# A change to a kernel

A Trainium2 kernel in raw Bass. Each change is traced through the code before it is run; then its result is given, and at the end why.

## The inputs

From the reference program:

~~~python
kernel_name = 'mk_conv_attn_hybrid_d2_conv_nhwc512_r4_12e8d4'
~~~

The reference program's inputs, by name, type and shape:

~~~text
x: float32 [8, 16, 16, 128]
L0_conv_Wf: float32 [128, 16]
L0_conv_bf: float32 [16]
L0_conv_Wg: float32 [128, 16]
L0_conv_bg: float32 [16]
L0_conv_Wh: float32 [128, 16]
L0_conv_bh: float32 [16]
L0_conv_Wv: float32 [16, 128]
L0_conv_bv: float32 [128]
L0_conv_gamma: float32 []
L1_attn_v: float32 [128, 1]
L1_attn_W1: float32 [128, 128]
L1_attn_W2: float32 [128, 128]
L1_attn_W3: float32 [128, 128]
L1_ffn_Wr: float32 [8, 128]
L1_ffn_br: float32 [8]
L1_ffn_W1: float32 [8, 128, 256]
L1_ffn_b1: float32 [8, 256]
L1_ffn_W2: float32 [8, 256, 128]
L1_ffn_b2: float32 [8, 128]
~~~

## The kernel

This version passes the check below. Parts that the changes do not touch are left out, as marked.

~~~python
from contextlib import ExitStack
import numpy as np
import concourse.bass as bass
from concourse import mybir
F32 = mybir.dt.float32
BF16 = mybir.dt.bfloat16
F16 = mybir.dt.float16
I32 = mybir.dt.int32
U32 = mybir.dt.uint32
ALU = mybir.AluOpType
ACT = mybir.ActivationFunctionType
AX_X = mybir.AxisListType.X
P = 128
B = 8
S = 256
D = 128
DH = 16
WIN = 5
OLD = WIN - 1
HALF = S // P
TS = 16
TILES = S // TS
E = 8
HID = 256
# ... lines 25 to 36 stand in the diff
    a = np.exp(np.log(1e-8) + NODE_H * np.arange(NODES)).astype(np.float32)
    h = np.float32(NODE_H)
    return a, h, float(np.sum(float(h) * np.tanh(a.astype(np.float64))))
def shape_constants():
# ... lines 41 to 52 stand in the diff
    x_tok_dram = x.rearrange("b h w c -> b (h w) c").rearrange("b (u p) c -> p (b u) c", p=P)
    out_dram = out.rearrange("b h w c -> b (h w) c")
    with ExitStack() as ctx:
        def sb(name, shape, dt=F32):
            return ctx.enter_context(nc.sbuf_tensor(name, shape, dt))
        def pair(name, shape, dt=F32):
            return [sb(f"{name}{i}", shape, dt) for i in range(2)]
        def sem(name):
            return ctx.enter_context(nc.semaphore(name))
        bank = [ctx.enter_context(nc.psum_tensor(f"bank{i}", [P, 512], F32)) for i in range(8)]
        cst = sb("cst", [P, 2 * P + 1 + E + W4])
        ident = cst[:, 0:P]
        fold_w = cst[:, P:2 * P]
        half_nodes = cst[0:NODES, 2 * P:2 * P + 1]
        iota8 = cst[:, 2 * P + 1:2 * P + 1 + E]
        g_init = cst[:, 2 * P + 1 + E:]
        w1 = sb("w1", [P, D])
        w2 = sb("w2", [P, D])
        w3 = sb("w3", [P, D])
        w13 = sb("w13", [P, D])
# ... lines 73 to 84 stand in the diff
        bhc = sb("bhc", [DH, 1])
        gam = sb("gam", [DH, 1])
        wv = sb("wv", [DH, P])
        bvc = sb("bvc", [P, 1])
        wr_rows = sb("wr_rows", [E, D])
        wrT = sb("wrT", [P, E])
        brb = sb("brb", [P, E])
        f1 = sb("f1", [P, E, HID])
        f2 = sb("f2", [P, UNITS, D])
        b1_rows = sb("b1_rows", [UNITS, P])
        b1T = sb("b1T", [P, UNITS])
        b2s = sb("b2s", [E, D])
        neghalf = sb("neghalf", [P, HALF])
        x_tok = sb("x_tok", [P, B * HALF, D])
        xT = sb("xT", [P, B, S])
# ... lines 100 to 116 left out
        hp = [sb(f"hp{i}", [P, S + WIN, B], F16) for i in range(2)]
        hst = pair("hst", [P, STG])
        hpst = [pair(f"hpst{i}_", [P, STG], F16) for i in range(2)]
        Tf = pair("Tf", [P, W5])
        Tp = [pair(f"Tp{i}_", [P, W5], F16) for i in range(2)]
        th = pair("th", [P, W5, 2])
        GF = pair("GF", [P, W4])
        Z = pair("Z", [NODES, W4])
        DE = pair("DE", [P, W5, 2])
        CC = pair("CC", [P, W5 + B, 2])
        Rp = [pair(f"Rp{i}_", [P, B], F16) for i in range(2)]
        yh = sb("yh", [P, B])
        ybuf = pair("ybuf", [P, TS, B])
        t2T = sb("t2T", [P, B, TS])
        acc = pair("acc", [P, D])
        mst = sb("mst", [P, 6])
        mmv = sb("mmv", [P, 2])
        mve = sb("mve", [P, 1])
        mrs = sb("mrs", [P, 1])
        xn = sb("xn", [P, D])
        xnT = [pair(f"xnT{i}_", [P, P], F16) for i in range(2)]
        lg = sb("lg", [P, E])
        top = sb("top", [P, 8])
        topi = sb("topi", [P, 8], U32)
        topf = sb("topf", [P, 8])
        mask0 = sb("mask0", [P, E])
        mask = sb("mask", [P, E])
# ... lines 144 to 153 stand in the diff
        psA = bank[0:2]
        psS = bank[2:4]
        psH = bank[4]
        psO = bank[5:7]
        psT = bank[7]
        ld_cst, ld_x, ld_w, ld_attn, ld_ffn = (sem(n) for n in ("ld_cst", "ld_x", "ld_w", "ld_attn", "ld_ffn"))
        prep = sem("prep")
        pads, init = sem("pads"), sem("init")
        xt_ps, xt_sb, xt_sb_act, fg_ps, fg_sb, hh_ps, hh_sb = (sem(n) for n in ("xt_ps", "xt_sb", "xt_sb_act", "fg_ps", "fg_sb", "hh_ps", "hh_sb"))
        wt_ps, wt_sb = sem("wt_ps"), sem("wt_sb")
        sc_ps, mx_done, exp_done, rs_done, pn_done = (sem(n) for n in ("sc_ps", "mx_done", "exp_done", "rs_done", "pn_done"))
        pt_ps, pt_sb, cx_ps, cx_sb, o_ps, t1_done = (sem(n) for n in ("pt_ps", "pt_sb", "cx_ps", "cx_sb", "o_ps", "t1_done"))
        tk_ps, bst_done, bmv_done, bve_done, brs_done, bnm_done = (
            sem(n) for n in ("tk_ps", "bst_done", "bmv_done", "bve_done", "brs_done", "bnm_done"))
        hn_done, ht_ps, ht_done = sem("hn_done"), sem("ht_ps"), sem("ht_done")
# ... lines 169 to 171 left out
        split, fsplit = sem("split"), sem("fsplit")
        projected = sem("projected")
        t1_ready = sem("t1_ready")
        tf_ready = sem("tf_ready")
        t2_ready = sem("t2_ready")
        score_ready = sem("score_ready")
# ... lines 178 to 181 left out
        r2_ready = sem("r2_ready")
        g_ready = sem("g_ready")
        f_ready = sem("f_ready")
        y_ready = sem("y_ready")
        yh_ready = sem("yh_ready")
        c_ready = sem("c_ready")
        d_ready = sem("d_ready")
        e_ready = sem("e_ready")
        t2_done, tok_ps, copied, stats, aggr, ve_done, rstd_done, xn_done, xn_ps, xnT_done, xnT2_done, lg_ps = (
            sem(n) for n in ("t2_done", "tok_ps", "copied", "stats", "aggr", "ve_done", "rstd_done", "xn_done",
                             "xn_ps", "xnT_done", "xnT2_done", "lg_ps"))
        lg_done, top_done, topi_done, topf_done, m0_done, mask_done, dl_done, ul_done, rl_done, r2_done, el_done = (
            sem(n) for n in ("lg_done", "top_done", "topi_done", "topf_done", "m0_done", "mask_done", "dl_done",
                             "ul_done", "rl_done", "r2_done", "el_done"))
        es_done, ers_done, comb_done, ct_ps, ct_done, b2_ps, b2_done = (
            sem(n) for n in ("es_done", "ers_done", "comb_done", "ct_ps", "ct_done", "b2_ps", "b2_done"))
# ... lines 198 to 204 stand in the diff
        def in5(ap):
            return ap.rearrange("p (w b) -> p w b", b=B)
        def over_tiles(eng, tile):
            for k in range(2):
                tile(k, TS * k, TS, True)
            with eng.Fori(0, (TILES - 2) // 2) as p:
                base = p * (2 * TS)
# ... lines 212 to 218 stand in the diff
            has, has2 = j >= 0 and not last, j2 >= 0
            unit = expert = None
            if i >= LEAD and has:
                unit = (j % 2, jb, i - LEAD)
            if i < LEAD and has2:
                unit = (j2 % 2, jb2, i - LEAD + UNITS)
            if i >= ACC_LAG and (i - ACC_LAG) % 2 == 0 and has:
                expert = (j % 2, jb, (i - ACC_LAG) // 2)
            if i < ACC_LAG and (i - ACC_LAG) % 2 == 0 and has2 and (i + TS - ACC_LAG) // 2 < E:
                expert = (j2 % 2, jb2, (i + TS - ACC_LAG) // 2)
            return ((j % 2, jb) if has else None), unit, expert
        @block.sync
        def _(sp):
            sp.dma_start(cst[:, :], consts).then_inc(ld_cst, 16)
            sp.dma_start(x_tok[:, :, :], x_tok_dram).then_inc(ld_x, 16)
            for dst, src in ((w1[:, :], W1), (w2[:, :], W2), (w3[:, :], W3), (vcol[:, :], v)):
                sp.dma_start(dst, src).then_inc(ld_w, 16)
            sp.dma_start(f1[:, :, :], F1.rearrange("e d h -> d e h")).then_inc(ld_ffn, 16)
# ... lines 237 to 240 left out
            staged = [(hT, hst, hst_loaded)] + [(hp[i], hpst[i], hpst_loaded[i]) for i in range(2)]
            for k in range(2):
                for src, dst, done in staged:
                    if k:
                        sp.wait_ge(done, 16)
                    sp.dma_start(dst[k][:, :], src[:, TS * k:TS * k + TS + WIN, :].rearrange("p t b -> p (t b)")
                                 ).then_inc(done, 16)
            def load(m, base):
                at = (base + TS) * B
                sp.wait_ge(th_ready, base + 1)
                for src, dst, done in staged:
                    flat = src[:, :, :].rearrange("p t b -> p (t b)")
                    sp.dma_start(dst[(m + 1) % 2][:, :], flat[:, bass.ds(at, STG)]).then_inc(done, 16)
            def store(j, base):
                end = base + TS
                sp.wait_ge(acc_done, end)
                sp.wait_ge(b2_done, end)
                sp.dma_start(out_dram[:, bass.ds(base, TS), :], acc[j % 2][:, :]).then_inc(stored, 16)
            load(1, TS)
            with sp.Fori(0, (TILES - 4) // 2) as p:
                base = p * (2 * TS)
                for m in (2, 3):
                    load(m, base + m * TS)
                    store(m - 2, base + (m - 2) * TS)
            load(TILES - 2, (TILES - 2) * TS)
            for j in range(TILES - 4, TILES):
                store(j, j * TS)
            sp.wait_ge(stored, (TILES + 1) * TS)
        @block.gpsimd
        def _(pool):
            for t in [hT] + hp:
                pool.memset(t[:, S:S + WIN, :], 0.0).then_inc(pads, 1)
            pool.memset(neghalf[:, :], -0.5).then_inc(pads, 1)
            pool.memset(acc[1][:, :], 0.0).then_inc(stored, TS)
            pool.wait_ge(pads, 4)
# ... lines 276 to 289 stand in the diff
                    jb = early[1]
                    pool.wait_ge(ve_done, jb + TS)
                    pool.tensor_tensor(mrs[:, :], mve[:, :], neghalf[:, 0:1], ALU.pow).then_inc(rstd_done, TS)
            over_tiles(pool, tile)
        @block.scalar
        def _(act):
            act.dma_start(wfg[:, 0:DH], Wf).then_inc(ld_attn, 16)
            act.dma_start(wfg[:, 32:32 + DH], Wg).then_inc(ld_attn, 16)
            act.dma_start(wh[:, :], Wh).then_inc(ld_attn, 16)
            act.dma_start(wv[:, :], Wv).then_inc(ld_attn, 16)
            act.dma_start(bfg[0:DH, :], bf.rearrange("(p o) -> p o", o=1)).then_inc(ld_attn, 16)
            act.dma_start(bfg[32:32 + DH, :], bg.rearrange("(p o) -> p o", o=1)).then_inc(ld_attn, 16)
            act.dma_start(bhc[:, :], bh.rearrange("(p o) -> p o", o=1)).then_inc(ld_attn, 16)
            act.dma_start(bvc[:, :], bv.rearrange("(p o) -> p o", o=1)).then_inc(ld_attn, 16)
            act.dma_start(gam[:, :], gamma.partition_broadcast(DH)).then_inc(ld_attn, 16)
            act.dma_start(brb[:, :], br.partition_broadcast(P)).then_inc(ld_ffn, 16)
# ... lines 306 to 308 left out
            for g in (1, 3):
                act.wait_ge(xt_ps, g + 1)
                act.copy(xT[:, 2 * g:2 * g + 2, :].rearrange("p b s -> p (b s)"), bank[g % 2][:, :]).then_inc(xt_sb_act, 1)
            act.wait_ge(hh_ps, 1)
            act.copy(hh[:, :, :].rearrange("p i d -> p (i d)"), bank[4][:, 0:B * HALF * DH]).then_inc(hh_sb, 1)
            def exp_rows(b):
# ... lines 315 to 317 left out
                for u in range(HALF):
                    act.activation(prob[b % 2][:, u, :], bank[b % 2][:, u * S:(u + 1) * S], ACT.Exp,
                                   bias=nmax[b % 2][:, u:u + 1], accum_out=esum[b % 2][:, u:u + 1]).then_inc(exp_done, 1)
            def copy_probT(b):
# ... lines 322 to 324 left out
                act.copy(probT[b % 2][:, :, :].rearrange("p j n -> p (j n)"), bank[2 + b % 2][:, :]).then_inc(pt_sb, 1)
            def normalise(b):
# ... lines 327 to 329 left out
                    act.wait_ge(ht_ps, b - 1)
                for u in range(HALF):
                    act.activation(hn[b % 2][:, u, :], bank[6][:, u * P:(u + 1) * P], ACT.Identity,
                                   bias=bnm[b % 2][:, u:u + 1], scale=brs[b % 2][:, u:u + 1]).then_inc(hn_done, 1)
            def copy_hT(b):
                act.wait_ge(ht_ps, b + 1)
                act.copy(hp[0][:, 0:S, b], bank[7][:, 0:S]).then_inc(h1_done, 1)
                act.copy(hT[:, 0:S, b], bank[7][:, 0:S]).then_inc(ht_done, 1)
            for i in range(B + 3):
                if i < B:
                    exp_rows(i)
                if 0 <= i - 1 < B:
                    copy_probT(i - 1)
                if 0 <= i - 2 < B:
                    normalise(i - 2)
# ... lines 345 to 352 stand in the diff
            tanh_of_item(1)
            act.wait_ge(z_ready, 1)
            act.activation(GF[1][0:NODES, :], Z[1][:, :], ACT.Tanh, bias=half_nodes, scale=half_nodes).then_inc(f_ready, 1)
            def tile(k, base, steps, chain):
                for i in range(steps):
                    first = k == 0 and i == 0
                    n = base + i
                    p = (i - 1) % 2
                    early, unit, _ = experts_step(k, base, i, k > TILES)
# ... lines 362 to 383 stand in the diff
            over_tiles(act, tile)
        @block.tensor
        def _(pe):
            pe.wait_ge(ld_cst, 16)
            pe.wait_ge(ld_x, 16)
            for g in range(4):
                if g >= 2:
                    pe.wait_ge((xt_sb, xt_sb_act)[g % 2], 1)
                for c in range(4):
                    mm = pe.transpose(bank[g % 2][:, c * P:(c + 1) * P], x_tok[:, 4 * g + c, :], ident)
                mm.then_inc(xt_ps, 1)
            pe.wait_ge(xt_sb, 2)
            pe.wait_ge(xt_sb_act, 2)
            pe.wait_ge(ld_attn, 16 * 9)
# ... lines 398 to 408 left out
            pe.transpose(bank[5][:, 0:E], wr_rows[:, :], ident[0:E, 0:E])
# ... lines 410 to 455 left out
                for u in range(HALF):
                    mm = pe.transpose(bank[7][:, u * P:(u + 1) * P], hn[b % 2][:, u, :], ident)
                mm.then_inc(ht_ps, 1)
            for i in range(B + 3):
                if i < B:
                    scores(i)
                if 0 <= i - 1 < B:
                    transpose_prob(i - 1)
                    context(i - 1)
                    project_out(i - 1)
                    transpose_t1(i - 1)
                if 0 <= i - 2 < B:
                    transpose_h(i - 2)
            for done in hpst_loaded:
# ... lines 470 to 494 stand in the diff
                    pe.transpose(psT[:, 0:P], t2T[:, :, :].rearrange("p b t -> p (b t)"), ident).then_inc(tok_ps, TS)
# ... lines 496 to 504 stand in the diff
                    mm.then_inc(lg_ps, TS)
# ... lines 506 to 512 stand in the diff
                for i in range(steps):
                    first = k == 0 and i == 0
# ... lines 515 to 537 stand in the diff
                        jp, jb, u = before
                        e, half = u // HH, u % HH
                        pe.wait_ge(gelu_done, jb + u + 1)
                        if half == 0 and not (k == 1 and e < 2):
                            pe.wait_ge(acc_done, jb + 2 * (e - 2) + 2)
                        mm = pe.matmul(psO[e % 2][:, 0:D], hid[u % 2][:, :], f2[:, u, :],
                                       start=(half == 0), stop=(half == HH - 1))
                        if half == HH - 1:
                            mm.then_inc(down_ps, 2)
                    if unit:
# ... lines 548 to 571 stand in the diff
            dve.tensor_tensor(w13[:, :], w1[:, :], w3[:, :], ALU.add).then_inc(prep, 1)
# ... lines 573 to 582 stand in the diff
            dve.tensor_copy(xT[:, 4:6, :].rearrange("p b s -> p (b s)"), bank[0][:, :]).then_inc(xt_sb, 1)
            dve.wait_ge(ld_attn, 16 * 9)
            for c in range(4):
                dve.wait_ge(fg_ps, c + 1)
                for dst, q in ((fT, 0), (gT, 32)):
                    dve.tensor_scalar(dst[:, 2 * c:2 * c + 2, :].rearrange("p b s -> p (b s)"),
                                      bank[2 + c % 2][q:q + DH, :], bfg[q:q + DH, 0:1], None, ALU.add
                                      ).then_inc(fg_sb, 1)
            dve.wait_ge(wt_ps, 1)
# ... lines 592 to 598 stand in the diff
                    dve.wait_ge(exp_done, 2 * (b - 1))
                dve.tensor_reduce(nmax[b % 2][:, :], bank[b % 2][:, :].rearrange("p (u m) -> p u m", u=HALF),
                                  AX_X, ALU.max, negate=True).then_inc(mx_done, 1)
            def normalise_prob(b):
                dve.wait_ge(exp_done, 2 * (b + 1))
                dve.reciprocal(rsum[b % 2][:, :], esum[b % 2][:, :]).then_inc(rs_done, 1)
                dve.wait_ge(rs_done, b + 1)
                for u in range(HALF):
                    ins = dve.tensor_scalar(prob[b % 2][:, u, :], prob[b % 2][:, u, :], rsum[b % 2][:, u:u + 1], None,
                                            ALU.mult)
                ins.then_inc(pn_done, 1)
            def context(b):
                dve.wait_ge(cx_ps, b + 1)
                if b >= 2:
                    dve.wait_ge(o_ps, b - 1)
                dve.tensor_scalar(ctxT[b % 2][:, :], bank[4][0:DH, 0:S], bhc[:, 0:1], gam[:, 0:1], ALU.add, ALU.mult
                                  ).then_inc(cx_sb, 1)
            def residual(b):
                dve.wait_ge(o_ps, b + 1)
                dve.scalar_tensor_tensor(t1T[:, :, b], bank[5][:, 0:S], bvc[:, 0:1], xT[:, b, :], ALU.add, ALU.add
                                         ).then_inc(t1_done, 1)
            def moments(b):
# ... lines 621 to 632 left out
                dve.tensor_scalar(bve[b % 2][:, :], bmv[b % 2][:, :, 1], EPS, None, ALU.add).then_inc(bve_done, 1)
# ... lines 634 to 636 left out
                dve.scalar_tensor_tensor(bnm[b % 2][:, :], bmv[b % 2][:, :, 0], -1.0, brs[b % 2][:, :], ALU.mult,
                                         ALU.mult).then_inc(bnm_done, 1)
            def second_part_h(b):
# ... lines 640 to 642 left out
                dve.tensor_tensor(hp[1][:, 0:S, b], bank[7][:, 0:S], hp[0][:, 0:S, b], ALU.subtract).then_inc(h2_done, 1)
# ... lines 644 to 653 left out
            for q in range(2):
                dve.memset(th[q][:, :, 0], 0.0).then_inc(init, 1)
                dve.memset(th[q][:, W4:W5, 1], 1.0).then_inc(init, 1)
                dve.memset(CC[q][:, :, :], 0.0).then_inc(init, 1)
                dve.memset(GF[q][NODES:P, :], 0.0).then_inc(init, 1)
                dve.memset(Z[q][:, :], 1.0).then_inc(z_ready if q == 1 else init, 1)
            dve.memset(Rp[0][0][:, :], 0.0).then_inc(r1_ready, 1)
            dve.memset(Rp[1][0][:, :], 0.0).then_inc(r2_ready, 1)
            dve.wait_ge(init, 9)
            dve.tensor_copy(GF[1][NODES:P, :], g_init[NODES:P, :]).then_inc(g_ready, 1)
            dve.wait_ge(tf_ready, 1)
            dve.wait_ge(t1_ready, 1)
            dve.tensor_tensor(Tp[1][1][:, :], Tf[1][:, :], Tp[0][1][:, :], ALU.subtract).then_inc(t2_ready, 1)
            dve.wait_ge(hst_loaded, 16)
            dve.tensor_copy(ybuf[0][:, 0, :], hst[0][:, 0:B]).then_inc(y_ready, 1)
            for side, ready in ((0, d_ready), (1, e_ready)):
                dve.tensor_scalar(DE[0][:, :, side].rearrange("p (w b) -> p w b", b=B), bc(hst[0][:, 0:B]), 0.5, None,
                                  ALU.mult).then_inc(ready, 1)
            def early_work(i, par, jb):
                n = jb + TS
                if i == 0:
                    dve.wait_ge(y_ready, n)
                    t1 = t1T[:, :, :].rearrange("p t b -> p (t b)")[:, bass.ds(jb * B, TS * B)]
                    dve.tensor_tensor(t2T[:, :, :].rearrange("p b t -> p t b"), in5(t1), ybuf[par][:, :, :], ALU.add
                                      ).then_inc(t2_done, TS)
# ... lines 679 to 687 stand in the diff
                    dve.wait_ge(aggr, n)
                    dve.tensor_scalar(mve[:, :], mmv[:, 1:2], EPS, None, ALU.add).then_inc(ve_done, TS)
                if i == 3:
                    dve.wait_ge(rstd_done, n)
# ... lines 692 to 726 stand in the diff
                    dve.reciprocal(ers[:, :], es[:, :]).then_inc(ers_done, TS)
                    dve.wait_ge(ers_done, n)
                    dve.wait_ge(mask_done, n)
                    dve.scalar_tensor_tensor(comb[par][:, :], el[:, :], ers[:, 0:1], mask[:, :], ALU.mult, ALU.mult
                                             ).then_inc(comb_done, TS)
# ... lines 732 to 744 stand in the diff
                    dve.wait_ge(comb_done, jb + TS)
# ... lines 746 to 752 stand in the diff
            def tile(k, base, steps, chain):
                for i in range(steps):
                    n = base + i
                    p, q = (i - 1) % 2, i % 2
                    early, _, expert = experts_step(k, base, i, k > TILES)
                    if chain and not (k == 0 and i == 0):
# ... lines 759 to 764 stand in the diff
                        mix(p, 0, B).then_inc(crit_ready, 1)
                        dve.scalar_tensor_tensor(Z[p][:, 0:W4 - B], th[p][0:NODES, B:W4, 1], -1.0,
                                                 th[p][0:NODES, B:W4, 1], ALU.mult, ALU.max).then_inc(z_ready, 1)
# ... lines 768 to 774 stand in the diff
                                                 ).then_inc(r2_ready, 1)
                        if i == 0:
                            dve.wait_ge(hst_loaded, base + TS)
                        y = ybuf[k % 2][:, i, :]
                        dve.scalar_tensor_tensor(y, attended, 0.0, hst[k % 2][:, i * B:(i + 1) * B], ALU.max, ALU.add
                                                 ).then_inc(y_ready, 1)
                        mix(p, B, W5).then_inc(c_ready, 1)
                        dve.wait_ge(y_ready, n + 1)
# ... lines 783 to 796 stand in the diff
        "L1_ffn_br", "L1_ffn_W1", "L1_ffn_b1", "L1_ffn_W2", "L1_ffn_b2"]
def kernel(**inputs):
    import numpy as _np
    import concourse.bacc as _bacc
    from concourse import mybir as _mybir
    from concourse.bass_utils import run_bass_kernel_spmd as _run
    nc = _bacc.Bacc("TRN2", target_bir_lowering=False, num_devices=1)
    arrays, args = {}, []
    for name in _INS:
        a = _np.ascontiguousarray(inputs[name])
        arrays[f"in_{name}_dram"] = a
        args.append(nc.dram_tensor(f"in_{name}_dram", a.shape, _mybir.dt.from_np(a.dtype), kind="ExternalInput").ap())
    c = shape_constants()
    arrays["shape_constants_dram"] = c
# ... lines 811 to 815 left out
~~~

## The check

Each version is built for the chip and then run in the instruction-level simulator with its race detector on. The run must end, and the outputs must be finite and agree with the reference within bounds. A version can fail by a data race, a semaphore race, a deadlock, NaN or inf, wrong values, a read of memory that it has not written, or a refusal by the build. The simulator fills memory that was never written with NaN and refuses most reads of bytes that still belong to an earlier tile.

## Change 1, to the kernel above

~~~diff
--- before.py
+++ after.py
@@ -25,12 +25,14 @@
 HH = HID // P
 UNITS = E * HH
 LEAD = 5
-ACC_LAG = 9
+ACC_LAG = 10
 W5 = WIN * B
 W4 = OLD * B
 HCOLS = (S + WIN) * B
 STG = (TS + WIN) * B
+B2_STEP = 13
 EPS = 1e-5
+WS = 64.0
 NODES = 64
 NODE_H = (np.log(22.0) - np.log(1e-8)) / (NODES - 1)
 def node_constants():
@@ -41,12 +43,12 @@
     a, h, _ = node_constants()
     c = np.zeros((P, 2 * P + 1 + E + W4), np.float32)
     c[:, 0:P] = np.eye(P)
-    c[0:NODES, P:2 * P] = h
+    c[0:NODES, P:2 * P] = h * np.float32(WS)
     c[NODES, P:2 * P] = 1.0
     c[0:NODES, 2 * P] = a / 2
     c[:, 2 * P + 1:2 * P + 1 + E] = np.arange(E)
     for j in range(OLD):
-        c[:, 2 * P + 1 + E + j * B:2 * P + 1 + E + (j + 1) * B] = -np.log(OLD - j)
+        c[:, 2 * P + 1 + E + j * B:2 * P + 1 + E + (j + 1) * B] = -np.log(OLD - j) * WS
     return c
 def build(nc, x, Wf, bf, Wg, bg, Wh, bh, Wv, bv, gamma, v, W1, W2, W3, Wr, br, F1, b1, F2, b2, consts, out):
     K0 = node_constants()[2]
@@ -73,12 +75,10 @@
         vcol = sb("vcol", [P, 1])
         vrep = sb("vrep", [P, P])
         def parts(name, n):
-            return [sb(f"{name}_{i}", [P, n], BF16) for i in range(3)]
+            return [sb(f"{name}_{i}", [P, n], F16) for i in range(2)]
         w2p, w3p, w13p, vp, nvp, wrp = (parts(n, P if n != "wrp" else E) for n in ("w2p", "w3p", "w13p", "vp", "nvp", "wrp"))
         f1p = parts("f1p", E * HID)
-        rest = sb("rest", [P, P])
-        rest_r = sb("rest_r", [P, E])
-        rest_f = sb("rest_f", [P, E * HID])
+        f1s = sb("f1s", [P, E * HID])
         wfg = sb("wfg", [P, 48])
         wh = sb("wh", [P, DH])
         bfg = sb("bfg", [48, 1])
@@ -144,10 +144,10 @@
         dl = sb("dl", [P, E])
         ul = sb("ul", [P, E])
         rl = sb("rl", [P, E])
-        r2 = sb("r2", [P, E])
         el = sb("el", [P, E])
         es = sb("es", [P, 1])
         ers = sb("ers", [P, 1])
+        r2 = sb("r2", [P, E])
         comb = pair("comb", [P, E])
         combT = sb("combT", [E, P])
         hid = pair("hid", [P, P])
@@ -198,7 +198,7 @@
         up_ps, gelu_done = sem("up_ps"), sem("gelu_done")
         down_ps, acc_done = sem("down_ps"), sem("acc_done")
         stored = sem("stored")
-        SPLITS = 4 * 4 + 3 + 4
+        SPLITS = 4 * 2 + 2 + 2
         block = ctx.enter_context(nc.Block())
         def bc(ap, n=WIN):
             return ap.unsqueeze(1).to_broadcast([P, n, B])
@@ -212,7 +212,7 @@
                 tile(2, base + 2 * TS, TS, True)
                 tile(3, base + 3 * TS, TS, True)
             tile(TILES, TS * TILES, TS, False)
-            tile(TILES + 1, TS * (TILES + 1), LEAD + ACC_LAG, False)
+            tile(TILES + 1, TS * (TILES + 1), ACC_LAG, False)
         def experts_step(k, base, i, last):
             j, jb = k - 1, base - TS
             j2, jb2 = k - 2, base - 2 * TS
@@ -276,14 +276,11 @@
             for b in range(B):
                 pool.wait_ge(bve_done, b + 1)
                 pool.tensor_tensor(brs[b % 2][:, :], bve[b % 2][:, :], neghalf[:, :], ALU.pow).then_inc(brs_done, 1)
-            whole = f1[:, :, :].rearrange("p e h -> p (e h)")
-            pool.tensor_copy(f1p[0][:, :], whole).then_inc(fsplit, 1)
+            pool.tensor_scalar(f1s[:, :], f1[:, :, :].rearrange("p e h -> p (e h)"), WS, None, ALU.mult).then_inc(fsplit, 1)
             pool.wait_ge(fsplit, 1)
-            pool.tensor_tensor(rest_f[:, :], whole, f1p[0][:, :], ALU.subtract).then_inc(fsplit, 1)
+            pool.tensor_copy(f1p[0][:, :], f1s[:, :]).then_inc(fsplit, 1)
             pool.wait_ge(fsplit, 2)
-            pool.tensor_copy(f1p[1][:, :], rest_f[:, :]).then_inc(fsplit, 1)
-            pool.wait_ge(fsplit, 3)
-            pool.tensor_tensor(f1p[2][:, :], rest_f[:, :], f1p[1][:, :], ALU.subtract).then_inc(fsplit, 1)
+            pool.tensor_tensor(f1p[1][:, :], f1s[:, :], f1p[0][:, :], ALU.subtract).then_inc(fsplit, 1)
             def tile(k, base, steps, chain):
                 early, _, _ = experts_step(k, base, 0, k > TILES)
                 if early:
@@ -345,8 +342,8 @@
                 if 0 <= i - 3 < B:
                     copy_hT(i - 3)
             def tanh_of_item(p):
-                act.activation(Tp[0][p][:, :], psA[p][:, 0:W5], ACT.Tanh).then_inc(t1_ready, 1)
-                act.activation(Tf[p][:, :], psA[p][:, 0:W5], ACT.Tanh).then_inc(tf_ready, 1)
+                act.activation(Tp[0][p][:, :], psA[p][:, 0:W5], ACT.Tanh, scale=1 / WS).then_inc(t1_ready, 1)
+                act.activation(Tf[p][:, :], psA[p][:, 0:W5], ACT.Tanh, scale=1 / WS).then_inc(tf_ready, 1)
             act.wait_ge(prep, 1)
             act.activation(ul[:, :], vrep[:, 0:E], ACT.Gelu)
             act.wait_ge(projected, 1)
@@ -362,22 +359,29 @@
                     if chain and not first:
                         act.wait_ge(projected, n + 1)
                         tanh_of_item(p)
-                    if early and i == 4:
-                        act.wait_ge(xn_ps, early[1] + TS)
-                        act.copy(xnT[0][early[0]][:, :], psT[:, 0:P]).then_inc(xnT_done, TS)
-                    if early and i == 7:
-                        act.wait_ge(dl_done, early[1] + TS)
-                        act.activation(ul[:, :], dl[:, :], ACT.Tanh, scale=0.5).then_inc(ul_done, TS)
                     _, before, _ = (experts_step(k, base, i - 1, k > TILES) if i else
                                     experts_step(k - 1, base - TS, TS - 1, k - 1 > TILES))
                     if before:
                         jp, jb, u = before
                         act.wait_ge(up_ps, jb + u + 1)
-                        act.activation(hid[u % 2][:, :], psH[:, 0:P], ACT.Gelu, bias=b1T[:, u:u + 1]
+                        act.activation(hid[u % 2][:, :], psH[:, 0:P], ACT.Gelu, bias=b1T[:, u:u + 1], scale=1 / WS
                                        ).then_inc(gelu_done, 1)
+                    if early:
+                        par, jb = early
+                        if i == 1:
+                            act.wait_ge(tok_ps, jb + TS)
+                            if k > 2:
+                                act.wait_ge(stored, jb)
+                            act.copy(acc[par][:, :], psT[:, 0:P]).then_inc(copied, TS)
+                        if i == 4:
+                            act.wait_ge(xn_ps, jb + TS)
+                            act.copy(xnT[0][par][:, :], psT[:, 0:P]).then_inc(xnT_done, TS)
+                        if i == 8:
+                            act.wait_ge(dl_done, jb + TS)
+                            act.activation(ul[:, :], dl[:, :], ACT.Tanh, scale=0.5).then_inc(ul_done, TS)
                     if chain and not first:
                         act.wait_ge(score_ready, n)
-                        act.activation(th[p][:, 0:W4, 1], psS[p][:, 0:W4], ACT.Tanh, bias=-K0 / 2, scale=0.5
+                        act.activation(th[p][:, 0:W4, 1], psS[p][:, 0:W4], ACT.Tanh, bias=-K0 / 2, scale=0.5 / WS
                                        ).then_inc(th_ready, 1)
                         act.wait_ge(z_ready, n + 1)
                         act.activation(GF[p][0:NODES, :], Z[p][:, :], ACT.Tanh, bias=half_nodes, scale=half_nodes).then_inc(f_ready, 1)
@@ -470,25 +474,16 @@
                 pe.wait_ge(done, 16)
             pe.wait_ge(exp_done, 2 * B)
             pe.wait_ge(split, SPLITS)
-            PRODUCTS = [(0, 0), (1, 0), (2, 0), (0, 1), (1, 1)]
-            def product(out, weight, data, start, stop, second=None):
-                for n, (i, j) in enumerate(PRODUCTS):
-                    if second and j == 1 and PRODUCTS[n - 1][1] == 0:
-                        pe.wait_ge(*second)
+            PRODUCTS = [(0, 0), (1, 0), (0, 1)]
+            def product(out, weight, data, start, stop, which=PRODUCTS):
+                for n, (i, j) in enumerate(which):
                     mm = pe.matmul(out, weight[i], data[j], start=(start and n == 0),
-                                   stop=(stop and n == len(PRODUCTS) - 1))
+                                   stop=(stop and n == len(which) - 1))
                 return mm
             w2w, w3w, w13w, vw, nvw = ([t[:, :] for t in w] for w in (w2p, w3p, w13p, vp, nvp))
             def targets(par, i):
                 return [hpst[j][par][:, i * B:(i + WIN) * B] for j in range(2)]
             product(psA[1][:, 0:W5], w2w, targets(0, 0), True, True).then_inc(projected, 1)
-            def open_item(i, par, n):
-                q = i % 2
-                pe.wait_ge(t2_ready, n + 1)
-                product(psS[q][:, 0:W4], nvw, [Tp[j][1 - q][:, B:W5] for j in range(2)], True, False)
-                product(psA[q][:, 0:W5], w2w, targets(par, i + 1), True, False)
-                product(in5(psA[q][:, 0:W5]), w13w, [bc(hpst[j][par][:, i * B:(i + 1) * B]) for j in range(2)],
-                        False, False)
             def early_work(i, par, jb):
                 if i == 0:
                     pe.wait_ge(t2_done, jb + TS)
@@ -496,9 +491,7 @@
                 if i == 3:
                     pe.wait_ge(xn_done, jb + TS)
                     pe.transpose(psT[:, 0:P], xn[:, :], ident).then_inc(xn_ps, TS)
-                if i == 4:
-                    pe.wait_ge(xnT_done, jb + TS)
-                    pe.wait_ge(xnT2_done, jb + TS)
+                if i == 5:
                     for n, (i3, j2) in enumerate(PRODUCTS):
                         mm = pe.matmul(psT[:, 0:E], xnT[j2][par][:, :], wrp[i3][:, :], start=(n == 0),
                                        stop=(n == len(PRODUCTS) - 1))
@@ -506,7 +499,7 @@
                 if i == 10:
                     pe.wait_ge(comb_done, jb + TS)
                     pe.transpose(psT[0:E, 0:P], comb[par][:, :], ident).then_inc(ct_ps, TS)
-                if i == 12:
+                if i == 11:
                     pe.wait_ge(ct_done, jb + TS)
                     pe.matmul(psT[:, 0:P], combT[:, :], b2s[:, :], start=True, stop=True).then_inc(b2_ps, TS)
             def tile(k, base, steps, chain):
@@ -515,23 +508,33 @@
                     n = base + i
                     p = (i - 1) % 2
                     early, unit, _ = experts_step(k, base, i, k > TILES)
+                    par, q = k % 2, i % 2
                     if chain and not first:
+                        relu = [bc(Rp[j][p][:, :]) for j in range(2)]
                         pe.wait_ge(r1_ready, n)
-                        product(in5(psA[p][:, 0:W5]), w3w, [bc(Rp[j][p][:, :]) for j in range(2)], False, True,
-                                second=(r2_ready, n)).then_inc(projected, 1)
+                        product(in5(psA[p][:, 0:W5]), w3w, relu, False, False, PRODUCTS[:2])
+                        pe.wait_ge(r2_ready, n)
+                        product(in5(psA[p][:, 0:W5]), w3w, relu, False, True, PRODUCTS[2:]).then_inc(projected, 1)
                         pe.wait_ge(f_ready, n)
                         pe.wait_ge(g_ready, n)
                         pe.matmul(psS[p][:, 0:W4], fold_w, GF[1 - p][:, :], start=False, stop=False)
+                        tanh4 = [Tp[j][p][:, 0:W4] for j in range(2)]
                         pe.wait_ge(t1_ready, n + 1)
-                        product(psS[p][:, 0:W4], vw, [Tp[j][p][:, 0:W4] for j in range(2)], False, True,
-                                second=(t2_ready, n + 1)).then_inc(score_ready, 1)
+                        product(psS[p][:, 0:W4], vw, tanh4, False, False, PRODUCTS[:2])
                     if chain:
                         if i == 0 and k > 0:
                             for done in hpst_loaded:
                                 pe.wait_ge(done, base + TS)
-                        open_item(i, k % 2, n)
-                    if early:
-                        early_work(i, *early)
+                        if first:
+                            pe.wait_ge(tf_ready, 1)
+                        product(psA[q][:, 0:W5], w2w, targets(par, i + 1), True, False)
+                        product(in5(psA[q][:, 0:W5]), w13w, [bc(hpst[j][par][:, i * B:(i + 1) * B]) for j in range(2)],
+                                False, False)
+                        pe.wait_ge(t2_ready, n + 1)
+                    if chain and not first:
+                        product(psS[p][:, 0:W4], vw, tanh4, False, True, PRODUCTS[2:]).then_inc(score_ready, 1)
+                    if chain:
+                        product(psS[q][:, 0:W4], nvw, [Tp[j][1 - q][:, B:W5] for j in range(2)], True, False)
                     _, before, _ = (experts_step(k, base, i - 1, k > TILES) if i else
                                     experts_step(k - 1, base - TS, TS - 1, k - 1 > TILES))
                     if before:
@@ -548,24 +551,24 @@
                         jp, jb, u = unit
                         if not before:
                             if k == 1 and u == 0:
-                                pe.wait_ge(fsplit, 4)
+                                pe.wait_ge(fsplit, 3)
                             else:
                                 pe.wait_ge(gelu_done, jb + u)
-                        product(psH[:, 0:P], [f1p[m][:, u * P:(u + 1) * P] for m in range(3)],
+                        if u == 0:
+                            pe.wait_ge(xnT_done, jb + TS)
+                            pe.wait_ge(xnT2_done, jb + TS)
+                        product(psH[:, 0:P], [f1p[m][:, u * P:(u + 1) * P] for m in range(2)],
                                 [xnT[m][jp][:, :] for m in range(2)], True, True).then_inc(up_ps, 1)
+                    if early:
+                        early_work(i, *early)
             over_tiles(pe, tile)
         @block.vector
         def _(dve):
-            def split3(whole, to, left, done):
-                dve.tensor_copy(to[0][:, :], whole).then_inc(split, 1)
+            def split2(whole, to, done):
+                dve.tensor_scalar(to[0][:, :], whole, WS, None, ALU.mult).then_inc(split, 1)
                 dve.wait_ge(split, done + 1)
-                dve.tensor_tensor(left, whole, to[0][:, :], ALU.subtract).then_inc(split, 1)
-                dve.wait_ge(split, done + 2)
-                dve.tensor_copy(to[1][:, :], left).then_inc(split, 1)
-                dve.wait_ge(split, done + 3)
-                dve.tensor_tensor(to[2][:, :], left, to[1][:, :], ALU.subtract).then_inc(split, 1)
-                dve.wait_ge(split, done + 4)
-                return done + 4
+                dve.scalar_tensor_tensor(to[1][:, :], whole, WS, to[0][:, :], ALU.mult, ALU.subtract).then_inc(split, 1)
+                return done + 2
             dve.memset(wfg[:, DH:32], 0.0)
             dve.wait_ge(ld_w, 16 * 4)
             dve.tensor_copy(vrep[:, :], vcol[:, 0:1].to_broadcast([P, P])).then_inc(prep, 1)
@@ -573,10 +576,11 @@
             dve.wait_ge(prep, 2)
             done = 0
             for whole, to in ((w2, w2p), (w3, w3p), (w13, w13p), (vrep, vp)):
-                done = split3(whole[:, :], to, rest[:, :], done)
-            for i in range(3):
+                done = split2(whole[:, :], to, done)
+            dve.wait_ge(split, done)
+            for i in range(2):
                 dve.tensor_scalar(nvp[i][:, :], vp[i][:, :], -1.0, None, ALU.mult).then_inc(split, 1)
-            done += 3
+            done += 2
             dve.wait_ge(xt_ps, 1)
             dve.tensor_copy(xT[:, 0:2, :].rearrange("p b s -> p (b s)"), bank[0][:, :]).then_inc(xt_sb, 1)
             dve.wait_ge(xt_ps, 3)
@@ -592,7 +596,7 @@
             dve.tensor_copy(wrT[:, :], bank[5][:, 0:E]).then_inc(prep, 1)
             dve.tensor_copy(b1T[:, :], bank[5][:, 64:64 + UNITS]).then_inc(wt_sb, 1)
             dve.wait_ge(prep, 3)
-            split3(wrT[:, :], wrp, rest_r[:, :], done)
+            split2(wrT[:, :], wrp, done)
             def row_max(b):
                 dve.wait_ge(sc_ps, b + 1)
                 if b >= 2:
@@ -679,9 +683,6 @@
                 if i == 1:
                     dve.wait_ge(tok_ps, n)
                     dve.bn_stats(mst[:, :], psT[:, 0:P]).then_inc(stats, TS)
-                    if not isinstance(jb, int) or jb >= TS:
-                        dve.wait_ge(stored, jb)
-                    dve.tensor_copy(acc[par][:, :], psT[:, 0:P]).then_inc(copied, TS)
                 if i == 2:
                     dve.wait_ge(stats, n)
                     dve.bn_aggr(mmv[:, :], mst[:, :]).then_inc(aggr, TS)
@@ -692,35 +693,36 @@
                     dve.wait_ge(copied, n)
                     dve.tensor_scalar(xn[:, :], acc[par][:, :], mmv[:, 0:1], mrs[:, 0:1], ALU.subtract, ALU.mult
                                       ).then_inc(xn_done, TS)
-                if i == 4:
+                if i == 5:
                     dve.wait_ge(xnT_done, n)
                     dve.tensor_tensor(xnT[1][par][:, :], psT[:, 0:P], xnT[0][par][:, :], ALU.subtract
                                       ).then_inc(xnT2_done, TS)
-                if i == 5:
+                if i == 6:
                     dve.wait_ge(lg_ps, n)
-                    dve.tensor_tensor(lg[:, :], psT[:, 0:E], brb[:, :], ALU.add).then_inc(lg_done, TS)
+                    dve.scalar_tensor_tensor(lg[:, :], psT[:, 0:E], 1 / WS, brb[:, :], ALU.mult, ALU.add
+                                             ).then_inc(lg_done, TS)
                     dve.wait_ge(lg_done, n)
                     dve.max(top[:, :], lg[:, :]).then_inc(top_done, TS)
-                if i == 6:
+                if i == 7:
                     dve.wait_ge(top_done, n)
+                    dve.max_index(topi[:, :], top[:, :], lg[:, :]).then_inc(topi_done, TS)
                     dve.tensor_scalar(dl[:, :], lg[:, :], top[:, 0:1], None, ALU.subtract).then_inc(dl_done, TS)
-                    dve.max_index(topi[:, :], top[:, :], lg[:, :]).then_inc(topi_done, TS)
                     dve.wait_ge(topi_done, n)
                     dve.tensor_copy(topf[:, :], topi[:, :]).then_inc(topf_done, TS)
-                if i == 7:
+                if i == 8:
                     dve.wait_ge(topf_done, n)
                     dve.tensor_scalar(mask0[:, :], iota8, topf[:, 0:1], None, ALU.is_equal).then_inc(m0_done, TS)
                     dve.wait_ge(m0_done, n)
                     dve.scalar_tensor_tensor(mask[:, :], iota8, topf[:, 1:2], mask0[:, :], ALU.is_equal, ALU.add
                                              ).then_inc(mask_done, TS)
-                if i == 8:
+                if i == 9:
                     dve.wait_ge(ul_done, n)
                     dve.tensor_scalar(rl[:, :], ul[:, :], -1.0, 1.0, ALU.mult, ALU.add).then_inc(rl_done, TS)
                     dve.wait_ge(rl_done, n)
                     dve.reciprocal(r2[:, :], rl[:, :]).then_inc(r2_done, TS)
                     dve.wait_ge(r2_done, n)
-                    dve.tensor_scalar(el[:, :], r2[:, :], 2.0, -1.0, ALU.mult, ALU.add).then_inc(el_done, TS)
-                if i == 9:
+                    dve.scalar_tensor_tensor(el[:, :], ul[:, :], 1.0, r2[:, :], ALU.add, ALU.mult).then_inc(el_done, TS)
+                if i == 10:
                     dve.wait_ge(el_done, n)
                     dve.reduce_sum(es[:, :], el[:, :], AX_X).then_inc(es_done, TS)
                     dve.wait_ge(es_done, n)
@@ -732,13 +734,17 @@
                 if i == 11:
                     dve.wait_ge(ct_ps, n)
                     dve.tensor_copy(combT[:, :], psT[0:E, 0:P]).then_inc(ct_done, TS)
-                if i == 13:
+                if i == B2_STEP:
                     dve.wait_ge(b2_ps, n)
-                    dve.wait_ge(acc_done, jb + 2 * ((i - ACC_LAG) // 2))
+                    dve.wait_ge(acc_done, jb + 2 * ((i - ACC_LAG + 1) // 2))
                     dve.tensor_tensor(acc[par][:, :], acc[par][:, :], psT[:, 0:P], ALU.add).then_inc(b2_done, TS)
             def mix(p, a, b):
                 flat = [t[p][:, a:b, :].rearrange("p c two -> p (c two)") for t in (CC, th, DE)]
                 return dve.tensor_tensor_scan(flat[0], flat[1], flat[2], 0.0, ALU.mult, ALU.add)
+            def halves(to, frm, side, by):
+                return dve.scalar_tensor_tensor(DE[to][:, :, side].rearrange("p (w b) -> p w b", b=B),
+                                                CC[frm][:, B:W5 + B, 1].rearrange("p (w b) -> p w b", b=B), by,
+                                                bc(yh[:, :]), ALU.mult, ALU.add)
             def add_expert(par, jb, e):
                 dve.wait_ge(down_ps, jb + 2 * (e + 1))
                 if e == 0:
@@ -746,7 +752,7 @@
                     dve.wait_ge(copied, jb + TS)
                 else:
                     dve.wait_ge(acc_done, jb + 2 * e)
-                if e == (13 - ACC_LAG) // 2:
+                if e == (B2_STEP + 1 - ACC_LAG) // 2:
                     dve.wait_ge(b2_done, jb + TS)
                 dve.scalar_tensor_tensor(acc[par][:, :], psO[e % 2][:, 0:D], comb[par][:, e:e + 1], acc[par][:, :],
                                          ALU.mult, ALU.add).then_inc(acc_done, 2)
@@ -759,6 +765,13 @@
                         dve.wait_ge(tf_ready, n + 1)
                         dve.tensor_tensor(Tp[1][p][:, :], Tf[p][:, :], Tp[0][p][:, :], ALU.subtract
                                           ).then_inc(t2_ready, 1)
+                        if not (k == 0 and i == 1):
+                            halves(p, q, 1, 0.5).then_inc(e_ready, 1)
+                    if early:
+                        early_work(i, *early)
+                    if expert:
+                        add_expert(*expert)
+                    if chain and not (k == 0 and i == 0):
                         dve.wait_ge(th_ready, n)
                         dve.wait_ge(d_ready, n)
                         dve.wait_ge(e_ready, n)
@@ -768,7 +781,7 @@
                         attended = CC[p][:, 0:B, 1]
                         dve.wait_ge(crit_ready, n)
                         dve.tensor_scalar(Rp[0][q][:, :], attended, 0.0, None, ALU.max).then_inc(r1_ready, 1)
-                        dve.tensor_scalar(GF[p][NODES:P, 0:W4 - B], psS[p][NODES:P, B:W4], -K0, 0.0, ALU.add, ALU.min
+                        dve.tensor_scalar(GF[p][NODES:P, 0:W4 - B], psS[p][NODES:P, B:W4], -K0 * WS, 0.0, ALU.add, ALU.min
                                           ).then_inc(g_ready, 1)
                         dve.wait_ge(r1_ready, n + 1)
                         dve.scalar_tensor_tensor(Rp[1][q][:, :], attended, 0.0, Rp[0][q][:, :], ALU.max, ALU.subtract
@@ -783,14 +796,7 @@
                         dve.tensor_scalar(yh[:, :], y, 0.5, None, ALU.mult).then_inc(yh_ready, 1)
                         dve.wait_ge(c_ready, n)
                         dve.wait_ge(yh_ready, n)
-                        for side, by, ready in ((0, -0.5, d_ready), (1, 0.5, e_ready)):
-                            dve.scalar_tensor_tensor(DE[q][:, :, side].rearrange("p (w b) -> p w b", b=B),
-                                                     CC[p][:, B:W5 + B, 1].rearrange("p (w b) -> p w b", b=B), by,
-                                                     bc(yh[:, :]), ALU.mult, ALU.add).then_inc(ready, 1)
-                    if early:
-                        early_work(i, *early)
-                    if expert:
-                        add_expert(*expert)
+                        halves(q, p, 0, -0.5).then_inc(d_ready, 1)
             over_tiles(dve, tile)
 _INS = ["x", "L0_conv_Wf", "L0_conv_bf", "L0_conv_Wg", "L0_conv_bg", "L0_conv_Wh", "L0_conv_bh", "L0_conv_Wv",
         "L0_conv_bv", "L0_conv_gamma", "L1_attn_v", "L1_attn_W1", "L1_attn_W2", "L1_attn_W3", "L1_ffn_Wr",
~~~

### Trace

1. Inventory, in diff order.
 - ACC_LAG 9→10, new B2_STEP=13 and WS=64. `fold_w` node rows and `g_init` are multiplied by WS.
 - `parts` becomes two F16 pieces; `rest*` goes and `f1s` comes. `r2` only moves. SPLITS=12. The last tile runs ACC_LAG steps.
 - Pool: scale, copy, subtract into `f1p`, with `fsplit` reaching 3.
 - ACT: scales of 1/WS; gelu now precedes the early work; the copy psT→`acc` moves here at i==1; `ul` is at i==8.
 - PE: three products per item; psA[q] opens before score_ready; early work moves to the end of the step; the xnT waits move to u==0; b2 is at i==11.
 - DVE: `split2`; the `acc` copy and its `stored` wait are removed; router steps shift by one; the b2 add uses B2_STEP; `halves` puts DE side 1 in the next step; early and expert work sit mid-step.

2. Scaling. The products, fold and GF carry 64 times the old value: `-K0 * WS` on GF, `0.5 / WS` on the tanh of psS, `1 / WS` on the psA tanh, gelu and logits. Row NODES of `fold_w` stays 1.0 because GF is already scaled, so node rows × 64 match it. `el=(1+u)*r2` with r2=1/(1-u) equals the old 2/(1-u)-1. Nothing is left unscaled.

3. Split counts. Four `split2` calls give 8, `nvp` gives 10, `wrp` gives 12, equal to SPLITS. For the second call done=2 and the wait is for 3, met by its own first write because the two before were counted 1 and 2. `dve.wait_ge(split, done)` covers both vp pieces before nvp. Pool writes f1s (1), f1p[0] (2) and f1p[1] (3), and PE waits `fsplit, 3`. Every new buffer has a writer ahead of its reader.

4. Are the DE halves right after the move? Step n has p=(i-1)%2. At n=1 the call is skipped and DE[0] side 1 comes from the preamble with e_ready=1. At n=2, `halves(p, q, 1, 0.5)` writes DE[1] from CC[0], which is what step 1 wrote as q from p. It raises e_ready to 2 and the mix waits for 2. `yh` is overwritten later in step 2, after `dve.wait_ge(e_ready, n)`. At n=255 the pattern is the same. This place is in order.

5. Could opening psA[q] early overwrite unread sums? Step n-1's tanh reads that bank; PE waited `t2_ready, n` in step n-1, and DVE raises it only after `tf_ready, n`. The earlier reads are complete. psS[q] opens after f_ready n and g_ready n, and th_ready n-1 precedes r1_ready n. psA and psS are separate banks, so a start in one leaves the other's written bits alone.

6. Do the shifted lags deadlock? Units: u=0 at i=5, u=10 at i=15, u=11..15 at i=0..4. Experts: e=0,1,2 at i=10,12,14, then e=3..7 at i=0..8. The down matmul of e=2 is at i=10 and waits acc_done jb+2; DVE adds e=0 in its step 10, before its th_ready wait, needing the earlier down_ps, comb_done and copied. PE i=10 then transposes comb, DVE i=11 copies it, PE i=11 multiplies. xnT_done and xnT2_done are waited under u==0 at i=5, ahead of `early_work`'s logits at i==5. The b2 add at i=13 waits jb+4, the sum after e=0 and e=1; e=2 waits b2_done. ten steps in the last tile reach e=7 at i=8. No cycle appears.

7. psT at i==1. ACT runs `act.copy(acc[par][:, :], psT[:, 0:P])` after tok_ps, and DVE runs `dve.bn_stats(mst[:, :], psT[:, 0:P])` after the same tok_ps. Neither waits for the other. The Trainium skill's PSUM page counts two engines reading one bank and quadrant at the same time as a collision. Both are reads, so bytes are not in conflict in a model; whether the detector counts read against read is not shown. This is an exposure on the chip at least. Later PE writes to psT are ordered: xn_done follows copied and the aggregate.

8. Who may overwrite acc[par]? The removed DVE block waited `stored, jb` whenever jb was dynamic or at least TS. The ACT version is `if k > 2: act.wait_ge(stored, jb)`. Is k the real tile number? `over_tiles` calls `tile(0..1)`, then in a Fori of 7 trips `tile(2, base + 2 * TS, ...)` and `tile(3, base + 3 * TS, ...)`. So k stays 2 for real tiles 2, 4, 6, ..., 14.

9. First trip, p=0, k=2: j=1, jb=16, acc[1]. The old wait for 16 covered Pool's memset of acc[1]. That is now reached only indirectly, through Pool's later queue work; this first trip is arguable.

10. Second trip, p=1, k=2: real tile 4, j=3, jb=48, par=1. Store 1 is the DMA reading `acc[1]`; its completion takes `stored` from 32 to 48, counting the 16 of the memset. ACT at i=1 waits tok_ps 64 only and writes acc[1]. Does some other wait imply stored≥48? Tile 3 (k=3, j=2) waited stored≥32, store 0 only. Tile 5 waits 64, which is later. SP's `load` for tile 4 is issued before store 1, and the load issued after it feeds tile 5. So hst_loaded does not close it. No printed wait in tile 4 before i=1 observes the end of store 1.

11. Middle and last trips agree: p=6, k=2 is tile 14, j=13, jb=208, acc[1] again, store 11 unwaited. In time, store 1 starts near i=9 of tile 3 and the overwrite comes about eight steps later, so the values are probably right. The order is nevertheless absent.

12. Weighing. Scaling, halves, accumulation groups and lags hold up. What remains is a DMA read of acc[1] against ACT's write from real tile 4 on, unordered in every schedule, and second the ACT/DVE overlap on psT. The forecast is a data race report. The doubt is whether the detector judges by order or by overlap in time.

Verdict before the run: it fails with a data race (chance of passing: 14 in 100).

### Result

The version failed with a data race.

~~~text
PsumBankConflict: PSUM bank conflict (core 0): DVE READ(bank7) and the earlier Activation READ(bank7) both use PSUM bank 7, partitions 0-31, and nothing orders them: the earlier instruction is Activation instruction #143 and engine DVE is only synchronized with Activation instructions through #142.
Prior Instruction I-468 : ACT TensorCopy out=[dt.float32@acc0_set:[[128, 128], [1, 128]]] in=[dt.float32@bank7_set:[[512, 128], [1, 128]]]  update:S[copied]+=16
Current Instruction I-3887 : DVE BNStats out=[dt.float32@mst_set:[[6, 128], [1, 6]]] in=[dt.float32@bank7_set:[[512, 128], [1, 128]]]  update:S[stats]+=16
~~~

## Trying a fix

Step 7 found it: ACT I-468 and DVE I-3887 read bank7 after the same `tok_ps`. Waiting on `copied` supplies the missing order, reusing an existing semaphore. Steps 8 to 11 found the missing `stored` wait at `k` equal to 2; the guard is mended too.

~~~diff
--- before.py
+++ after.py
@@ -371,5 +371,5 @@
                         if i == 1:
                             act.wait_ge(tok_ps, jb + TS)
-                            if k > 2:
+                            if k > 1:
                                 act.wait_ge(stored, jb)
                             act.copy(acc[par][:, :], psT[:, 0:P]).then_inc(copied, TS)
@@ -682,5 +682,5 @@
                                       ).then_inc(t2_done, TS)
                 if i == 1:
-                    dve.wait_ge(tok_ps, n)
+                    dve.wait_ge(copied, n)
                     dve.bn_stats(mst[:, :], psT[:, 0:P]).then_inc(stats, TS)
                 if i == 2:
~~~

`copied` follows ACT's read, which follows `tok_ps`, so `bn_stats` is ordered after both. ACT's copy at step 1 needs only PE's step 0, the start of PE's step 1 and DVE's step 0, so no cycle is expected. `stored` reaches `jb` when store j-2 ends, and that store needs nothing later than the copy. A second fault, perhaps in the fp16 values or left-out lines, is the remaining risk; passing is likelier. Chance of passing: 78 in 100.

The patched version passed the check.

The run confirms that the two edits together pass; it was not on a chip. Waiting on `copied` cures the reported pair and gives up the overlap of the two `psT` reads. It also puts `bn_stats` behind ACT's `stored` wait, which that read does not need. The guard `if k > 1` closes the gap on `acc[1]`, but no run tested that hunk alone. At j = 1 the awaited 16 is the count that Pool's memset of `acc[1]` gives; only from j = 2 on does the end of store j-2 bring `stored` to `jb`.

## Why change 1 failed

The rule comes from the message and from the Trainium skill's PSUM page: two engines must be ordered per bank and quadrant, reads against reads included. Before the change both reads of `psT` stood on DVE, one behind the other, so no second engine was involved. The page says that overlapping reads raise `PSUM_COLLISION` and mostly return wrong data, so on a chip the values read from `psT` would be at risk when they overlap (not run).

The trace in hindsight. The forecast was right, but it led with a pair other than the reported one: step 12 ranked the `acc[1]` store first and psT "second". The reported pair is the psT one, already exposed in tile 1 (k = 1, i = 1), whereas the `acc[1]` gap starts at real tile 4. Step 7 found the true pair but left open whether read against read counts; the result settles that it does. Steps 8 to 11 recount correctly: tile 4 has jb = 48, store 1 lifts `stored` from 32 to 48, and tile 14 has jb = 208. That gap is likely a real second race, not run alone; the patched version waits there. Step 9 left the memset order open; with `k > 1` the wait for 16 covers it again.

To carry over. When a PSUM read moves to another engine, look for a chain of waits that orders it against every access, read or write, by a different engine to that bank and quadrant; a shared wait on the producer orders neither reader against the other.
